# A change to a kernel

A Trainium2 kernel in raw Bass. Each change is traced through the code before it is run; then its result is given, and at the end why.

## The inputs

From the reference program:

~~~python
kernel_name = 'mk_gnn_ffn_d2_gnn_r8_821e35'
~~~

The reference program's inputs, by name, type and shape:

~~~text
x: float32 [6250, 256]
src: int32 [106250]
dst: int32 [106250]
edge_attr_64: float32 [106250, 64]
L0_gnn_W: float32 [256, 256]
L0_gnn_att_src: float32 [4, 64]
L0_gnn_att_dst: float32 [4, 64]
L0_gnn_bias: float32 [256]
L0_ffn_router_w1: float32 [256, 128]
L0_ffn_router_b1: float32 [128]
L0_ffn_router_w2: float32 [128, 6]
L0_ffn_router_b2: float32 [6]
L0_ffn_expert_w1: float32 [6, 256, 256]
L0_ffn_expert_b1: float32 [6, 256]
L0_ffn_expert_w2: float32 [6, 256, 256]
L0_ffn_expert_b2: float32 [6, 256]
L0_ffn_expert_w3: float32 [6, 256, 256]
L0_ffn_expert_b3: float32 [6, 256]
L1_gnn_W1: float32 [256, 320]
L1_gnn_W2: float32 [256, 256]
L1_gnn_att_l: float32 [1, 256]
L1_gnn_att_r: float32 [1, 256]
L1_gnn_bias: float32 [256]
L1_ffn_Wr: float32 [256, 8]
L1_ffn_br: float32 [8]
L1_ffn_W1: float32 [8, 256, 256]
L1_ffn_b1: float32 [8, 256]
L1_ffn_g1: float32 [8, 256]
L1_ffn_be1: float32 [8, 256]
L1_ffn_m1: float32 [8, 256]
L1_ffn_v1: float32 [8, 256]
L1_ffn_W2: float32 [8, 256, 256]
L1_ffn_b2: float32 [8, 256]
L1_ffn_g2: float32 [8, 256]
L1_ffn_be2: float32 [8, 256]
L1_ffn_m2: float32 [8, 256]
L1_ffn_v2: float32 [8, 256]
L1_ffn_Wo: float32 [8, 256, 256]
L1_ffn_bo: float32 [8, 256]
~~~

## The kernel

This version passes the check below. Parts that the changes do not touch are left out, as marked.

~~~python
from contextlib import ExitStack
import numpy as np
import concourse.bass as bass
from concourse import mybir
F32 = mybir.dt.float32
I32 = mybir.dt.int32
BF16 = mybir.dt.bfloat16
ALU = mybir.AluOpType
ACT = mybir.ActivationFunctionType
AX = mybir.AxisListType
P = 128
N = 6250
D = 256
TN = 125
NT = N // TN
E = 106250
EP = 125
EC = E // EP
C = 2
UE = P * C
UNITS = (E + (UE - 1) * NT) // UE
U = 8
SU = (UNITS + U - 1) // U
Q = U * C
CP = 4
V = Q // CP
LOG_UE = 8
EPAD = E + UE
KU = 4
SHIFT = 16384
AE = 64
RING = 3
LAG = 5
CUTS = (slice(0, 112), slice(112, 125))
ND = len(CUTS) * 16
# ... lines 36 to 52 left out
def build(nc, a, out):
    ctx = ExitStack()
    with ctx:
        def sb(name, shape, dt=F32, scope=ctx):
            return scope.enter_context(nc.sbuf_tensor(name, shape, dt))
        sems = {}
        stage = [0]
        def S(name):
            if name not in sems:
                sems[name] = nc.alloc_semaphore(name=f"{name}_{stage[0]}")
            return sems[name]
# ... lines 64 to 68 left out
        def after(eng, name, count):
            if not isinstance(count, int) or count > 0:
                eng.wait_ge(S(name), count)
        def held(eng, name):
            eng.sem_inc(S(name), 1)
        def copy(out_, in_):
# ... lines 75 to 81 stand in the diff
        xs_d = nc.dram_tensor("expert_in", [N, D], F32).ap()
        router_d = nc.dram_tensor("router_rows", [EXPERTS[1], D], F32).ap()
        y_d = nc.dram_tensor("expert_out", [XTILES * XT, D], F32).ap()
        rows_d = [nc.dram_tensor(f"rows{l}", [N + 1, HEADS[l] * (D // HEADS[l] + 1)], F32).ap() for l in (0, 1)]
        X = sb("X", [TN, NT, D])
        ident = sb("ident", [P, P])
        iota_b = sb("iota_b", [P, P], BF16)
        nid = sb("nid", [P, NT])
        ones = sb("ones", [P, P])
# ... lines 91 to 98 stand in the diff
        fresh = sb("fresh", [P, KU * P])
        ue_bc = sb("ue_bc", [EP, AE])
        def paced(eng, slot, total, ring, head, tail):
# ... lines 102 to 110 left out
        def late(i, k):
            return not isinstance(i, int) or i >= k
        def xtile(t):
            return X[:, bass.ds(t, 1), :].rearrange("p o d -> p (o d)")
        def rows(l, acc, pos_i, share, pre, sc):
            H = HEADS[l]
            DH = D // H
            W = DH + 1
            HW = H * W
# ... lines 120 to 129 left out
            bias = sb(p + "bias", [TN, D], F32, sc)
            if l == 0:
                att = sb(p + "att", [P, 2, D], F32, sc)
                prod = sb(p + "prod", [P, 2, 2, D], F32, sc)
                src_t = sb("src_t", [EP, EC], I32, sc)
                dst_t = sb("dst_t", [EP, EC], I32, sc)
# ... lines 136 to 144 stand in the diff
                pad_row = sb("pad_row", [1, HW], F32, sc)
                below = sb("below", [NT, EC], F32, sc)
                int_col = sb("int_col", [P, 1], I32, sc)
                col = sb("col", [P, 1], F32, sc)
                whole = sb("whole", [EP, NT], F32, sc)
                whole_n = sb("whole_n", [EP, NT], F32, sc)
                torn = sb("torn", [EP, NT], F32, sc)
                part = sb("part", [NT, 2], F32, sc)
                part_d = sb("part_d", [NT, NT], F32, sc)
                int_n = sb("int_n", [P, P], I32, sc)
# ... lines 155 to 195 left out
            with nc.Block() as block:
                @block.sync
                def _(sp):
# ... lines 199 to 201 left out
                    if l == 0:
                        for c in CUTS:
                            sp.dma_start(dst_t[c, :], a["dst"].rearrange("(p c) -> p c", p=EP)[c]).then_inc(S("dst_in"), 16)
                        for i in range(4):
                            load_x(i, i)
                        for c in CUTS:
                            sp.dma_start(src_t[c, :], a["src"].rearrange("(p c) -> p c", p=EP)[c]).then_inc(S("src_in"), 16)
# ... lines 209 to 212 left out
                        sp.dma_start(attr[:, :, :], a["L1_gnn_att_r"].rearrange("z (o p) -> p o z", p=P), allow_slow_non_contiguous=True).then_inc(S(p + "w"), 16)
                    sp.dma_start(bias[:, :], a[f"L{l}_gnn_bias"].rearrange("(o d) -> o d", o=1).broadcast_to([TN, D])).then_inc(S(p + "bias"), 16)
# ... lines 215 to 221 stand in the diff
                    else:
                        for q, nm in enumerate(names):
# ... lines 224 to 228 left out
                    def slot(i, r, t):
                        if l == 0 and (not isinstance(i, int) or i + 4 < NG):
                            sp.wait_ge(S(p + f"x_in{r}"), t * ND + ND)
                            held(sp, p + "x_seen")
                            load_x(i + 4, r)
                        if grouped(i, 2):
                            sp.wait_ge(S(p + "evac"), i - 1)
                            held(sp, p + "evac_seen")
                            from_ = acc[:, bass.ds((i - 2) * GT * HW, GT * HW)].rearrange("p (u w) -> p u w", u=GT) if l == 0 else T[:, r % 2, :, :]
                            for c in CUTS:
                                sp.dma_start(rows_d[l][bass.ds((i - 2) * GN, GN), :].rearrange("(u p) w -> p u w", p=TN)[c], from_[c]).then_inc(S(p + f"row_out{r % 2}"), 16)
                    if l == 0:
# ... lines 241 to 246 left out
                            for r in range(4):
                                slot(it * 4 + (4 + r), r, it + 1)
# ... lines 249 to 263 stand in the diff
                        sp.wait_ge(S("ewrT"), 1)
                        sp.dma_start(router_d, ewrT[:, :]).then_inc(S("router_out"), 16)
# ... lines 266 to 268 left out
                    sp.wait_ge(S(p + "row_out0"), ND * ((NG + 1) // 2))
                    sp.wait_ge(S(p + "row_out1"), ND * (NG // 2))
                    held(sp, p + "rows_stored")
                @block.gpsimd
                def _(pool):
                    if l == 0:
                        nc.gpsimd.memset(ident[:, :], 0.0).then_inc(S("ident_zero"), 1)
# ... lines 276 to 280 left out
                        nc.gpsimd.iota(int_u[:, :], pattern=[[1, KU]], base=0, channel_multiplier=KU).then_inc(S("iotas"), 1)
                        pool.wait_ge(S("ident_zero"), 1)
                        nc.gpsimd.affine_select(out=ident[:, :], in_=ident[:, :], compare_op=ALU.not_equal, fill=1.0,
                                                base=0, pattern=[[-1, P]], channel_multiplier=1)
                        nc.gpsimd.memset(eps_ln[:, :], LN_EPS)
                        nc.gpsimd.memset(eps_bn[:, :], BN_EPS)
# ... lines 287 to 295 stand in the diff
                        nc.gpsimd.memset(pad_pack[:, :, 1:2].bitcast(F32), -1.0).then_inc(S("pads_set"), 1)
                        pool.wait_ge(S(p + "bias"), 16)
                        def slot(i, r, t):
                            if grouped(i, 1):
                                pool.wait_ge(S(p + "xn"), i)
                                held(pool, p + "xn_seen_pool")
                                xt = X[:, bass.ds((i - 1) * GT, GT), :]
                                nc.gpsimd.tensor_tensor(xt, xt, bias[:, :].unsqueeze(1).broadcast_to([TN, GT, D]), ALU.add).then_inc(S(p + "shifted"), 1)
# ... lines 304 to 313 left out
                def _(pe):
                    if l == 0:
# ... lines 316 to 322 left out
                        nc.tensor.matmul(bank[6][0:NT, 0:EC - 512], torn[:, :], dstz[:, 512:EC], start=True, stop=True).then_inc(S("row_picked"), 1)
# ... lines 324 to 364 left out
                def _(act):
# ... lines 366 to 374 left out
                    def slot(i, r, t):
                        if grouped(i, 1):
# ... lines 377 to 379 left out
                            nc.scalar.copy(xnT[:, (r - 1) % 2, :, :], bank[(r - 1) % 2][:, :].rearrange("p (k n) -> p k n", k=2)[:, :, 0:GN]).then_inc(S(p + "xnT"), 1)
                        if grouped(i, 0):
                            act.wait_ge(S(p + "ag"), i * GT + GT)
                            nc.scalar.activation(sd[:, r, :], ag[:, r, :, 1], ACT.Sqrt, bias=eps_ln[0:TN, :]).then_inc(S(p + "sd"), 1)
                        if grouped(i, 2):
                            act.wait_ge(S(p + "row_mm"), i - 1)
                            if l == 1 and late(i, 4):
                                act.wait_ge(S(p + f"row_out{r % 2}"), (t * 2 + r // 2 - 1) * ND)
# ... lines 388 to 393 left out
                        if l == 1 and isinstance(i, int) and i == 3:
                            act.wait_ge(S("etab_mm"), 1)
                            nc.scalar.copy(ewrT[:, :], bank[3][0:NX, 0:2 * P]).then_inc(S("ewrT"), 1)
# ... lines 397 to 406 left out
                def _(v):
                    if l == 0:
# ... lines 409 to 418 left out
                        nc.vector.tensor_copy(attl_b[:, :, :], attl[:, :, :].broadcast_to([P, 2, EP])).then_inc(S("attl_b"), 1)
                        v.wait_ge(S("dst_in"), ND)
                        nc.vector.tensor_scalar(dstz[:, :], dst_t[:, :], float(-SHIFT), None, ALU.add).then_inc(S("dstz"), 1)
                        v.wait_ge(S("bound"), 2)
                        v.wait_ge(S("dstz"), 1)
                        nc.vector.tensor_scalar(whole[:, :], bound[0:EP, :], dstz[:, EC - 1:EC], None, ALU.is_gt).then_inc(S("whole"), 1)
                        v.wait_ge(S("whole"), 1)
                        nc.vector.scalar_tensor_tensor(torn[:, :], bound[0:EP, :], dstz[:, 0:1], whole[:, :], ALU.is_gt, ALU.subtract).then_inc(S("torn"), 1)
                        nc.vector.tensor_scalar(whole_n[:, :], whole[:, :], float(EC), None, ALU.mult).then_inc(S("whole"), 1)
# ... lines 428 to 444 left out
                    if l == 1:
                        v.wait_ge(S(p + "bias"), 16)
# ... lines 447 to 451 left out
                    def torn_rows():
# ... lines 453 to 458 left out
                        nc.vector.tensor_scalar(part_d[:, :], ident[0:NT, 0:NT], part[:, 0:1], None, ALU.mult).then_inc(S("part_d"), 1)
# ... lines 460 to 483 left out
                    def slot(i, r, t):
                        r1 = (r - 1) % 4
                        if grouped(i, 0):
                            if l == 0:
                                v.wait_ge(S(p + f"x_in{r}"), t * ND + ND)
# ... lines 489 to 501 left out
                        if grouped(i, 1):
                            v.wait_ge(S(p + "sd"), i)
                            nc.vector.reciprocal(rs[:, r1, :], sd[:, r1, :]).then_inc(S(p + "rs"), 1)
# ... lines 505 to 525 left out
                        if l == 1 and grouped(i, 1):
# ... lines 527 to 529 left out
                            nc.vector.tensor_tensor(xt, xt, bias[:, :].unsqueeze(1).broadcast_to([TN, GT, D]), ALU.add)
                        if l == 0 and isinstance(i, int) and i == 0:
                            torn_rows()
                        if l == 0 and isinstance(i, int) and i == 1:
                            tile_units()
                        if l == 0 and isinstance(i, int) and i == 2:
                            unit_table()
# ... lines 537 to 547 stand in the diff
                        for q in range(2):
                            o = 5 * q
                            nc.vector.reciprocal(sc_c[:, q, :, :], sc_c[:, q, :, :]).then_inc(S("bn_step"), 1)
                            nc.vector.tensor_tensor(bi_c[:, q, :, :], etab[:, :, o, :], etab[:, :, o + 3, :], ALU.subtract)
                            v.wait_ge(S("bn_step"), 3 * q + 1)
                            nc.vector.tensor_tensor(sc_c[:, q, :, :], sc_c[:, q, :, :], etab[:, :, o + 1, :], ALU.mult).then_inc(S("bn_step"), 1)
                            v.wait_ge(S("bn_step"), 3 * q + 2)
                            nc.vector.tensor_tensor(bi_c[:, q, :, :], bi_c[:, q, :, :], sc_c[:, q, :, :], ALU.mult).then_inc(S("bn_step"), 1)
                            v.wait_ge(S("bn_step"), 3 * q + 3)
# ... lines 557 to 563 stand in the diff
        def attention(l, acc, sc):
            H = HEADS[l]
            DH = D // H
            W = DH + 1
            HW = H * W
            slope = SLOPES[l]
            p = f"g{l}_"
            QH = Q * H
            KT = 2 if l == 0 else 1
            KM = KT + 2
            K3 = C + 1
# ... lines 575 to 581 stand in the diff
                M = sb(p + "M", [P, MR, CP, TN], F32, sc)
            G = sb(p + "G", [P, RING, Q, HW], F32, sc)
            MB_row = sb(p + "MB", [P, RING, Q * TN + (P - TN)], F32 if l == 0 else BF16, sc)
            MB = MB_row[:, :, 0:Q * TN].rearrange("p r (q n) -> p r q n", n=TN)
            MT = sb(p + "MT", [TN, MR, CP, P], BF16, sc)
            mt_d = sb(p + "mt_d", [TN, 2, CP, P], BF16, sc)
            dloc = sb(p + "dloc", [P, RING, Q, H], F32, sc)
            LT = sb(p + "LT", [QH, P], F32, sc)
            NEQ = sb(p + "NEQ", [QH, P + 1], F32, sc)
            FB = sb(p + "FB", [QH, P], F32, sc)
            RUN = LT
            SEL = FB
            RS = sb(p + "RS", [P, 3, Q, H], BF16, sc)
# ... lines 595 to 611 left out
            rowT_ps = bank[0][0:QH, 0:2 * P]
# ... lines 613 to 618 left out
            def hot(r, q):
                row = MB_row[:, r, q * TN:q * TN + P]
# ... lines 621 to 626 left out
            def has(i, lag):
                return not isinstance(i, int) or lag <= i < SU + lag
            def filled(t, r, k, n):
                return (t + 1 - (k - r + RING - 1) // RING) * n
            def packs(t, r):
                return (t if r == 0 else t + 1) * 16 * U
            def turn(r, k, v_):
                return ((r - k) % RING * V + v_) % MR
            def scaled_acc(k, i, u):
                return (i - k) * NA + own.index(u) + 1
# ... lines 637 to 645 stand in the diff
                            held(sp, p + "rows_seen")
                            after(sp, p + "dloc", i - (RING - 1))
                            held(sp, p + "dloc_seen")
# ... lines 649 to 675 stand in the diff
                    def slot(i, r, t):
                        if not has(i, 0):
                            return
                        if i:
                            pool.wait_ge(S(p + f"pack_in{r}"), packs(t, r))
                        if isinstance(i, int) and i == RING - 1:
                            pool.wait_ge(S(p + "tab"), 6)
                        for u in range(U):
                            if late(i, RING):
                                after(pool, p + "summed", i * U - U * RING + (u + 1))
                            if i == 0:
                                pool.wait_ge(S(p + f"first_pack{u}"), 16)
                            held(pool, p + "pool_seen")
                            for q in range(u * C, (u + 1) * C):
                                nc.gpsimd.indirect_dma_start(G[:, r, q, :], None, rows_d[l],
                                                             bass.IndirectOffsetOnAxis(ap=pack[:, r, q, 0:1], axis=0)).then_inc(S(p + f"rows_in{r}"), 16)
                    run(pool, slot)
                @block.tensor
                def _(pe):
                    def slot(i, r, t):
                        r1 = (r - 1) % RING
                        one = has(i, 1)
                        def spread(v_):
# ... lines 699 to 709 stand in the diff
                            rk = (r - k) % RING
                            if u % 2 == 0:
                                pe.wait_ge(S(p + "scaled"), i * V - k * V + (u // 2 + 1))
                            if u >= 3 or late(i, k + 1):
                                after(pe, p + "acc", i * U - k * U + (u - 2))
                            for c in range(C):
                                q = u * C + c
                                left = MB[:, rk, q, :] if l == 0 else M[:, turn(r, k, u // 2), q % CP, :]
                                mm_ = nc.tensor.matmul(sum_bank(r, k, u)[0:TN, 0:HW], left, G[:, rk, q, :], start=(c == 0), stop=(c == C - 1))
                            mm_.then_inc(S(p + "summed"), 1)
                        if one:
                            if l == 0:
                                pe.wait_ge(S(p + f"rows_in{r1}"), filled(t, r, 1, 16 * Q))
# ... lines 723 to 731 left out
                            nc.tensor.transpose(rowT_ps[:, P:2 * P], dloc[:, r1, :, :].rearrange("p q h -> p (q h)"), ident[:, :]).then_inc(S(p + "rowT"), 1)
# ... lines 733 to 738 left out
                        if one:
# ... lines 740 to 742 left out
                            nc.tensor.transpose(selT_ps[:, QH:2 * QH], NEQ[:, 1:P + 1], ident[0:QH, 0:QH]).then_inc(S(p + "selT"), 1)
                        sums(2, 0)
                        if one:
                            pe.wait_ge(S(p + "MB"), i * V)
# ... lines 747 to 749 left out
                            for q in range(Q):
                                mm_ = nc.tensor.matmul(V_ps[:, q * 3 * H:(q + 1) * 3 * H], hot(r1, q), RS[:, :, q, :], start=True, stop=True)
                            mm_.then_inc(S(p + "V"), 1)
# ... lines 753 to 756 left out
                        if one:
                            pe.wait_ge(S(p + "rhs"), i)
                            pe.wait_ge(S(p + "MT"), i * V)
                            if late(i, 2):
                                after(pe, p + "xs", i - 1)
                            for q in range(Q):
                                mm_ = nc.tensor.matmul(Xe_ps[:, q * 6 * H:(q + 1) * 6 * H], MT[:, turn(r, 1, q // CP), q % CP, :],
                                                       rhs[:, q // C, :, 0:KM:KM - 1, :], start=True, stop=True)
                            mm_.then_inc(S(p + "Xe"), 1)
# ... lines 766 to 768 left out
                def _(act):
                    tile_regs = [[act.alloc_register(f"{p}atile{k}_{u}") for u in range(U)] for k in range(RING)]
                    def slot(i, r, t):
                        r1, r2 = (r - 1) % RING, (r - 2) % RING
                        one, two = has(i, 1), has(i, 2)
                        def place(v_):
                            if not one:
                                return
# ... lines 777 to 787 stand in the diff
                            act.wait_ge(S(p + "mt_abs"), i * V - V + (v_ + 1))
                            if late(i, 3 if v_ < 2 else 2):
                                after(act, p + "Xe", i - 2 if v_ < 2 else i - 1)
                            nc.scalar.activation(MT[:, turn(r, 1, v_), :, :], mt_d[:, v_ % 2, :, :], ACT.Relu, bias=ones[0:TN, 0:1], scale=-1.0).then_inc(S(p + "MT"), 1)
                        def lower(k, u):
                            if u not in own or not has(i, k):
                                return
                            rk = (r - k) % RING
                            j = act.snap(tile_regs[rk][u], min_val=0, max_val=NT - 1)
                            if u == own[0]:
                                act.wait_ge(S(p + "c1"), i - k + 1)
                            if u or late(i, k + 1):
                                after(act, p + "acc", i * U - k * U + u)
# ... lines 801 to 804 left out
                        if one:
                            act.reg_load(tile_regs[r1], unit_j[0:1, bass.ds(i * U - U, U)])
                            act.wait_ge(S(p + "rowT"), i)
# ... lines 808 to 813 stand in the diff
                                nc.scalar.activation(G[:, r2, :, :].rearrange("p q (h w) -> p q h w", h=H)[:, :, :, DH], te[:, :, :], ACT.Exp)
                            nc.scalar.activation(w_ps, te[:, :, :], ACT.Exp).then_inc(S(p + "w"), 1)
# ... lines 816 to 820 left out
                        if one:
# ... lines 822 to 824 left out
                            nc.scalar.copy(RS[:, 0:2, :, :].rearrange("p k q h -> p (k q h)"), selT_ps).then_inc(S(p + "RS_hi"), 1)
# ... lines 826 to 847 left out
                        if one:
                            act.wait_ge(S(p + "delta"), i)
                            if late(i, RING + 1):
                                after(act, p + "acc", i * U - U * RING)
                            nc.scalar.activation(c1[:, r1, :, :], delta[:, :, :], ACT.Exp).then_inc(S(p + "c1"), 1)
# ... lines 853 to 858 stand in the diff
                    nc.vector.memset(SB[:, :, :], -BIG)
                    v.wait_ge(S(p + "SA_set"), 1)
# ... lines 861 to 873 left out
                    nc.vector.tensor_tensor(tabr[:, :, :, :], tabf[:, :, :, :], tab[:, :, 0, :, :], ALU.subtract).then_inc(S(p + "tab"), 1)
# ... lines 875 to 877 left out
                    nc.vector.tensor_tensor(tab[:, :, 2, :, :], tabr[:, :, :, :], tab[:, :, 1, :, :], ALU.subtract).then_inc(S(p + "tab"), 1)
# ... lines 879 to 882 left out
                    def slot(i, r, t):
                        r1, r2 = (r - 1) % RING, (r - 2) % RING
# ... lines 885 to 920 left out
                        def incidence(v_):
# ... lines 922 to 930 left out
                            nc.vector.tensor_tensor(MB[:, r, at, :], iota_b[:, 0:TN].unsqueeze(1).broadcast_to([P, CP, TN]),
                                                    dloc[:, r, at, 0:1].broadcast_to([P, CP, TN]), ALU.is_equal).then_inc(S(p + "MB"), 1)
                        if two:
                            v.reg_load(tile_regs[r2], unit_j[0:1, bass.ds(i * U - 2 * U, U)])
                        if one and l == 1:
                            v.wait_ge(S(p + f"rows_in{r1}"), filled(t, r, 1, 16 * Q))
                            v.wait_ge(S(p + f"q_in{r1}"), filled(t, r, 1, 16 * U))
                            nc.vector.tensor_tensor(b[:, r1, :, :], G[:, r1, :, DH:W], qe[:, r1, :].unsqueeze(2), ALU.add).then_inc(S(p + "b"), 1)
                        if cur:
                            if i == 0:
                                for u in range(U):
                                    v.wait_ge(S(p + f"first_pack{u}"), 16)
                            else:
                                v.wait_ge(S(p + f"pack_in{r}"), packs(t, r))
                            if late(i, RING):
                                after(v, p + "rowT", i - RING + 1)
                            nc.vector.tensor_tensor(dloc[:, r, :, :].rearrange("p (u c) h -> p u c h", u=U),
                                                    pack[:, r, :, 1:2].bitcast(F32).rearrange("p (u c) o -> p u c o", u=U).broadcast_to([P, U, C, H]),
                                                    ubase[:, bass.ds(i * U, U)].unsqueeze(2).unsqueeze(3).broadcast_to([P, U, C, H]),
                                                    ALU.subtract).then_inc(S(p + "dloc"), 1)
# ... lines 951 to 958 left out
                        if one:
                            v.wait_ge(S(p + "LT"), i)
                            if late(i, 2):
                                after(v, p + "selT", i - 1)
                            nc.vector.tensor_tensor(NEQ[:, 1:P], LT[:, 1:P], LT[:, 0:P - 1], ALU.not_equal).then_inc(S(p + "NEQ"), 1)
# ... lines 964 to 969 left out
                        if two:
                            v.wait_ge(S(p + "le"), i - 1)
                            nc.vector.tensor_tensor(te[:, :, :], le, xs[:, :, 1, :], ALU.subtract).then_inc(S(p + "te"), 1)
                        if one:
                            v.wait_ge(S(p + "FB"), i)
                            nc.vector.tensor_tensor_scan(RUN[:, :], FB[:, :], rowT_ps[:, 0:P], 0.0, ALU.add, ALU.max).then_inc(S(p + "RUN"), 1)
                            v.wait_ge(S(p + "RUN"), i)
                            nc.vector.tensor_tensor(SEL[:, :], RUN[:, :], NEQ[:, 1:P + 1], ALU.mult).then_inc(S(p + "SEL"), 1)
                        scale(0)
                        merge(3, 4)
                        merge(3, 5)
                        if one:
                            v.wait_ge(S(p + "RS_hi"), i)
                            nc.vector.tensor_tensor(RS[:, 2, :, :].rearrange("p q h -> p (q h)"), selT_ps[:, 0:QH], RS[:, 0, :, :].rearrange("p q h -> p (q h)"),
                                                    ALU.subtract).then_inc(S(p + "RS"), 1)
# ... lines 985 to 1001 left out
                        if one:
                            v.wait_ge(S(p + "V"), i)
# ... lines 1004 to 1020 left out
                            nc.vector.tensor_tensor(zz[:, :, :, :], units(SO)[:, :, 0:K3:C, :], adz[:, :, 0:1, :].broadcast_to([TN, U, 2, H]), ALU.add).then_inc(S(p + "zz"), 1)
# ... lines 1022 to 1029 left out
                            nc.vector.tensor_tensor(mres[:, :, :, :], lk[:, :, :, :], rhs[:, :, 0, KT:KM, :], ALU.subtract).then_inc(S(p + "mres"), 1)
                            if late(i, 2):
                                after(v, p + "c1", i - 1)
                            nc.vector.tensor_tensor(delta[:, :, :], lk[:, :, 0, :], lk[:, :, 1, :], ALU.subtract).then_inc(S(p + "delta"), 1)
# ... lines 1034 to 1036 left out
                            nc.vector.tensor_tensor(rhs[:, :, 2, KT:KM, :], mres[:, :, :, :], rhs[:, :, 1, KT:KM, :], ALU.subtract).then_inc(S(p + "rhs"), 1)
# ... lines 1038 to 1047 left out
        def dense_experts(acc, pre, sc):
# ... lines 1049 to 1051 left out
            FIRST, STATIC, EACH = 2, 6, 4
# ... lines 1053 to 1083 left out
            with nc.Block() as block:
                @block.sync
                def _(sp):
# ... lines 1087 to 1096 left out
                    def slot(i, r, t):
                        if late(i, 1):
                            sp.wait_ge(S(p + "group"), i)
                            held(sp, p + "group_seen")
                            for c in CUTS:
                                sp.dma_start(out_v[c, bass.ds((i - 1) * GT, GT), :], X[c, bass.ds((i - 1) * GT, GT), :]).then_inc(S("out_done"), 16)
                    run(sp, slot)
                    slot(NG, NG % 2, NG // 2)
                    sp.wait_ge(S("out_done"), ND * NG)
                @block.tensor
                def _(pe):
# ... lines 1108 to 1142 left out
                    def slot(i, r, t):
                        for e in range(NX):
                            d = (e - 1) % NX
                            j = i if e else i - 1
                            if e or late(i, 1):
                                layer2(j, i * NX + e - 1, d)
                            layer1(i, r, e)
                            if e or late(i, 1):
                                layer3(j, i * NX + e - 1, d)
                            if follows(i):
                                if e == 4:
                                    turn(i + 1, 1 - r)
# ... lines 1155 to 1159 left out
                def _(act):
                    def turned(g, r):
                        act.wait_ge(S(p + "xT"), g + 1)
                        nc.scalar.copy(xnT[:, r, :, :], bank[6][:, :].rearrange("p (k n) -> p k n", k=2)[:, :, 0:GN]).then_inc(S(p + "xnT"), 1)
# ... lines 1164 to 1166 left out
                    def relu(q, i, n, e):
# ... lines 1168 to 1172 left out
                        for m in range(2):
                            ins = nc.scalar.activation((h1 if q == 0 else h2[:, e % 2, :, :])[:, m, :], bank[2 * q + m][:, 0:GN], ACT.Relu,
                                                       bias=bi_c[:, q, m, e:e + 1], scale=sc_c[:, q, m, e:e + 1])
                        ins.then_inc(S(p + f"h{q + 1}"), 1)
                    def slot(i, r, t):
                        for e in range(NX):
                            if e or late(i, 1):
                                relu(1, i if e else i - 1, i * NX + e - 1, (e - 1) % NX)
                            relu(0, i, i * NX + e, e)
                            if isinstance(i, int) and i == 0 and e == 1:
                                weigh(0)
                            if follows(i):
                                if e == 4:
                                    turned(i + 1, 1 - r)
                                if e == 5:
                                    weigh(i + 1)
# ... lines 1189 to 1191 left out
                    nc.scalar.activation(std[:, :], mv[:, 0:GT, 1], ACT.Sqrt, bias=eps_ln[0:TN, :]).then_inc(S(p + "std"), 1)
# ... lines 1193 to 1196 left out
                def _(v):
# ... lines 1198 to 1245 left out
                    def shares(g, r):
# ... lines 1247 to 1251 left out
                        nc.vector.tensor_tensor(lg[:, :, :], lg[:, :, :], lmax[:, :, :].broadcast_to([TN, GT, NX]), ALU.subtract).then_inc(S(p + "lowered"), 1)
# ... lines 1253 to 1280 left out
                    def slot(i, r, t):
                        early = isinstance(i, int) and i < STATIC
                        lo = FIRST + i * EACH if early else 0
# ... lines 1284 to 1316 left out
                    v.wait_ge(S(p + "wrb_in"), ND)
# ... lines 1318 to 1321 left out
                    v.wait_ge(S(p + "bo_in"), ND)
# ... lines 1323 to 1326 left out
        def route(acc, wts, biases, lg, sc):
            NX = EXPERTS[0]
            H = HEADS[0]
            DH = D // H
            W = DH + 1
            HW = H * W
# ... lines 1333 to 1350 left out
            with nc.Block() as block:
                @block.sync
                def _(sp):
                    def slot(i, r, t):
                        if grouped(i, 1):
                            sp.wait_ge(S(p + "xn"), i)
                            held(sp, p + "xn_seen")
                            for c in CUTS:
                                sp.dma_start(xs_d[bass.ds((i - 1) * GN, GN), :].rearrange("(u p) d -> p u d", p=TN)[c], xn[c, (r - 1) % 4, :, :]).then_inc(S(p + f"xs_out{(r - 1) % 4}"), 16)
# ... lines 1360 to 1364 left out
                    for k in range(4):
                        sp.wait_ge(S(p + f"xs_out{k}"), ND * ((NG + 3 - k) // 4))
                    sp.wait_ge(S(p + "experts_in"), 16 * 7)
                @block.tensor
                def _(pe):
# ... lines 1370 to 1373 left out
                    def slot(i, r, t):
                        r1, r2 = (r - 1) % 2, r % 2
                        if grouped(i, 3):
                            pe.wait_ge(S(p + "rhT"), i - 2)
                            if late(i, 5):
                                pe.wait_ge(S(p + "lg"), i - 4)
                            for u in range(GT):
                                mm = nc.tensor.matmul(bank[4 + r1][0:TN, u * 16:u * 16 + NX], rhT[:, r1, u * TN:(u + 1) * TN], wr2[:, :], start=True, stop=True)
                            mm.then_inc(S(p + "lg_mm"), 1)
                        if grouped(i, 2):
                            pe.wait_ge(S(p + "xnT"), i - 1)
                            if late(i, 4):
                                pe.wait_ge(S(p + "rhT"), i - 3)
                            for k in range(2):
                                mm = nc.tensor.matmul(bank[2 + r2][:, 0:GN], wr[:, k, :], xnT[:, r2, k, :], start=(k == 0), stop=(k == 1))
                            mm.then_inc(S(p + "rh_mm"), 1)
                        if grouped(i, 1):
                            pe.wait_ge(S(p + "xn"), i)
                            if late(i, 3):
                                pe.wait_ge(S(p + "xnT"), i - 2)
                            for u in range(GT):
                                for k in range(2):
                                    mm = nc.tensor.transpose(bank[r1][:, k * 256 + u * TN:k * 256 + (u + 1) * TN], xn[:, (r - 1) % 4, u, k * P:(k + 1) * P], ident[0:TN, 0:TN])
                            mm.then_inc(S(p + "xT"), 1)
                    run(pe, slot)
                @block.scalar
                def _(act):
# ... lines 1401 to 1409 left out
                    def slot(i, r, t):
                        r1, r2 = (r - 1) % 2, r % 2
                        if grouped(i, 2):
                            act.wait_ge(S(p + "rh_mm"), i - 1)
                            if late(i, 4):
                                act.wait_ge(S(p + "lg_mm"), i - 3)
                            nc.scalar.activation(rhT[:, r2, :], bank[2 + r2][:, 0:GN], ACT.Relu, bias=br1[:, :]).then_inc(S(p + "rhT"), 1)
                        if grouped(i, 1):
                            act.wait_ge(S(p + "xT"), i)
                            if late(i, 3):
                                act.wait_ge(S(p + "rh_mm"), i - 2)
                            nc.scalar.copy(xnT[:, r1, :, :], bank[r1][:, :].rearrange("p (k n) -> p k n", k=2)[:, :, 0:GN]).then_inc(S(p + "xnT"), 1)
                        if grouped(i, 0):
                            act.wait_ge(S(p + "ag"), i * GT + GT)
                            nc.scalar.activation(sd[:, r, :], ag[:, r, :, 1], ACT.Sqrt, bias=eps_ln[0:TN, :]).then_inc(S(p + "sd"), 1)
                    run(act, slot)
                @block.vector
                def _(v):
# ... lines 1428 to 1433 left out
                    def slot(i, r, t):
                        r1 = (r - 1) % 4
# ... lines 1436 to 1474 left out
        def sort(lg, pos_i, share, ids, tile_e, sc):
# ... lines 1476 to 1478 left out
            before = sb(p + "before", [TN, NX, NX], F32, sc)
# ... lines 1480 to 1499 left out
            lo_i = sb(p + "lo_i", [TN, NT, 2], I32, sc)
            lo = sb(p + "lo", [TN, NT * 2], F32, sc)
# ... lines 1502 to 1511 left out
            with nc.Block() as block:
                @block.gpsimd
                def _(pool):
# ... lines 1515 to 1527 left out
                def _(act):
# ... lines 1529 to 1533 left out
                def _(pe):
# ... lines 1535 to 1547 left out
                def _(v):
# ... lines 1549 to 1620 left out
        def picked_experts(acc, wts, biases, ids, tile_e, sc):
# ... lines 1622 to 1639 left out
            def has(i, lag):
                return not isinstance(i, int) or lag <= i < XTILES + lag
            def late(i, k):
                return not isinstance(i, int) or i >= k
# ... lines 1644 to 1648 left out
            with nc.Block() as block:
                @block.sync
                def _(sp):
                    def slot(i, r, t):
                        if not isinstance(i, int) or i < NE:
                            if late(i, ER):
                                sp.wait_ge(S(p + "q_mul"), i - ER + 1)
                            for c in CUTS:
                                sp.dma_start(ea_t[c, i % ER, :, :], ea_v[c, bass.ds(i * EB, EB), :]).then_inc(S(p + f"ea_in{i % ER}"), 16)
                        if has(i, 3):
                            sp.wait_ge(S(p + "y"), i - 2)
                            held(sp, p + "y_seen")
                            sp.dma_start(y_d[bass.ds((i - 3) * XT, XT), :].rearrange("(u p) d -> p u d", p=P), y[:, (r - 3) % 2, :, :]).then_inc(S(p + f"y_out{(r - 3) % 2}"), 16)
# ... lines 1662 to 1669 left out
                def _(pool):
# ... lines 1671 to 1677 left out
                def _(pe):
# ... lines 1679 to 1725 left out
                def _(act):
                    e_regs = [act.alloc_register(f"{p}act_e{k}") for k in range(4)]
                    def slot(i, r, t):
                        if has(i, 0):
                            act.reg_load(e_regs[r], tile_e[0:1, bass.ds(i, 1)])
                            act.wait_ge(S(p + "turned"), i + 1)
                            if late(i, 2):
                                act.wait_ge(S(p + "h1_mm"), i - 1)
                            nc.scalar.copy(xT[:, r % 2, :, :], bank[r % 2][:, :].rearrange("p (k n) -> p k n", k=2)).then_inc(S(p + "xT"), 1)
                        for q in range(2):
                            if has(i, q + 1):
                                e = act.snap(e_regs[(r - q - 1) % 4], min_val=0, max_val=NX - 1)
                                act.wait_ge(S(p + f"h{q + 1}_mm"), i - q)
                                if late(i, q + 3):
                                    act.wait_ge(S(p + ("h2_mm", "y_mm")[q]), i - q - 2)
                                held(act, p + "mm_seen")
                                for m in range(2):
                                    ins = nc.scalar.activation((h1, h2)[q][:, (r - q - 1) % 2, m, :], half(2 + 2 * q + (r - q - 1) % 2, m), ACT.Relu,
                                                               bias=biases[:, m, q, bass.ds(e, 1)])
                                ins.then_inc(S(p + f"h{q + 1}"), 1)
                    run(act, slot)
                @block.vector
                def _(v):
# ... lines 1749 to 1824 left out
~~~

## The check

Each version is built for the chip and then run in the instruction-level simulator with its race detector on. The run must end, and the outputs must be finite and agree with the reference within bounds. A version can fail by a data race, a semaphore race, a deadlock, NaN or inf, wrong values, a read of memory that it has not written, or a refusal by the build. The simulator fills memory that was never written with NaN and refuses most reads of bytes that still belong to an earlier tile. The race detector takes semaphore waits and drains, with what follows from them, as order. Queue order serves between TensorE's matmuls and transposes, except in the row-tile case below; on another engine it does not order a compute instruction's write after an earlier compute instruction's read, whatever the distance. It also counts as data races, when nothing orders them, two engines on one PSUM bank and 32-partition quadrant, reads included; two matmuls from different row tiles of one tiling mode into one bank and quadrant; and two Pool instructions in which different Q7 cores both read or both write the same 16 partitions, the cores being counted from each operand's start partition. A wait on an engine's compute instruction covers its earlier compute instructions. Most reads of SBUF or PSUM bytes last written under another tensor's name are refused, padding included.

## Change 1, to the kernel above

~~~diff
--- before.py
+++ after.py
@@ -75,7 +75,6 @@
             return nc.vector.tensor_scalar(out_, in_, 1.0, None, ALU.mult)
         bank = [ctx.enter_context(nc.psum_tensor(f"bank{k}", [P, 512], F32)) for k in range(8)]
         pack_d = nc.dram_tensor("edge_pack", [EPAD, 2], I32).ap()
-        dst_d = nc.dram_tensor("edge_dst", [2, EPAD], BF16).ap()
         ubase_d = nc.dram_tensor("unit_base", [KU * P], F32).ap()
         q_d = nc.dram_tensor("edge_q", [EPAD], F32).ap()
         unit_d = nc.dram_tensor("unit_table", [KU * P, 2], I32).ap()
@@ -91,8 +90,7 @@
         unit_i = sb("unit_i", [1, KU * P], I32)
         ubase = sb("ubase", [P, KU * P])
         unit_j = sb("unit_j", [1, KU * P], I32)
-        unode = sb("unode", [P, KU * P])
-        ones_bf = sb("ones_bf", [2, TN], BF16)
+        minus_n = sb("minus_n", [P, 1])
         eps_ln = sb("eps_ln", [P, 1])
         eps_bn = sb("eps_bn", [P, 1])
         ad = [sb(f"ad{l}", [TN, NT * HEADS[l]]) for l in (0, 1)]
@@ -136,9 +134,6 @@
                 dstz = sb("dstz", [EP, EC], F32, sc)
                 pack_t = sb("pack_t", [EP, EC, 2], I32, sc)
                 pad_pack = sb("pad_pack", [P, C, 2], I32, sc)
-                pad_hl = sb("pad_hl", [P, 2, C], BF16, sc)
-                lo_i = sb("lo_i", [EP, EC], I32, sc)
-                hl = sb("hl", [EP, 2, EC], BF16, sc)
                 base = sb("base", [P, NT], F32, sc)
                 ub = sb("ub", [P, KU], F32, sc)
                 pad_q = sb("pad_q", [P, C], F32, sc)
@@ -215,7 +210,6 @@
                     if l == 0:
                         sp.wait_ge(S("pads_set"), 1)
                         sp.dma_start(pack_d[E:EPAD, :].rearrange("(p c) k -> p c k", p=P), pad_pack[:, :, :]).then_inc(S("pad_out"), 16)
-                        sp.dma_start(dst_d[:, E:EPAD].rearrange("k (p c) -> p k c", p=P), pad_hl[:, :, :]).then_inc(S("pad_out"), 16)
                         for k in (0, 1):
                             sp.dma_start(rows_d[k][N:N + 1, :], pad_row[:, 0:HEADS[k] * (D // HEADS[k] + 1)]).then_inc(S("pad_out"), 16)
                         sp.dma_start(q_d[E:EPAD].rearrange("(p c) -> p c", p=P), pad_q[:, :]).then_inc(S("pad_out"), 16)
@@ -249,15 +243,14 @@
                         sp.wait_ge(S("pack_made"), 1)
                         for c in CUTS:
                             sp.dma_start(pack_d[0:E, :].rearrange("(p c) k -> p c k", p=EP)[c], pack_t[c, :, :]).then_inc(S("pack_out"), 16)
-                            sp.dma_start(dst_d[:, 0:E].rearrange("k (p c) -> p k c", p=EP)[c], hl[c, :, :]).then_inc(S("pack_out"), 16)
                         sp.wait_ge(S("unit_out"), 32)
                         sp.dma_start(ubase[:, :], ubase_d.rearrange("(o u) -> o u", o=1).broadcast_to([P, KU * P])).then_inc(S("ubase_in"), 16)
                         sp.dma_start(unit_j[:, :], unit_d.rearrange("(o u) t -> o u t", o=1)[:, :, 1], allow_slow_non_contiguous=True).then_inc(S("unit_in"), 16)
                         sp.dma_start(unit_i[:, :], unit_d.rearrange("(o u) t -> o u t", o=1)[:, :, 0], allow_slow_non_contiguous=True).then_inc(S("unit_in"), 16)
                         for i in range(NG - 5, NG + 2):
                             slot(i, i % 4, i // 4)
-                        sp.wait_ge(S("pad_out"), 80)
-                        sp.wait_ge(S("pack_out"), 2 * ND)
+                        sp.wait_ge(S("pad_out"), 64)
+                        sp.wait_ge(S("pack_out"), ND)
                         sp.wait_ge(S("unit_in"), 32)
                     else:
                         run(sp, slot)
@@ -287,9 +280,6 @@
                         nc.gpsimd.memset(ones[:, :], 1.0)
                         nc.gpsimd.memset(zeros[:, :], 0.0)
                         nc.gpsimd.memset(ptr[:, 0:1], 0.0).then_inc(S("fills"), 1)
-                        nc.gpsimd.memset(pad_hl[:, 0, :], -1.0)
-                        nc.gpsimd.memset(pad_hl[:, 1, :], 0.0)
-                        nc.gpsimd.memset(ones_bf[:, :], 1.0)
                         nc.gpsimd.memset(pad_q[:, :], 0.0)
                         nc.gpsimd.memset(pad_row[:, :], 0.0)
                         nc.gpsimd.memset(pad_pack[:, :, 0:1], N)
@@ -537,11 +527,7 @@
                         if l == 0 and isinstance(i, int) and i == 3:
                             v.wait_ge(S("src_in"), ND)
                             nc.vector.tensor_copy(pack_t[:, :, 0], src_t[:, :])
-                            nc.vector.tensor_copy(pack_t[:, :, 1].bitcast(F32), dst_t[:, :])
-                            nc.vector.tensor_scalar(lo_i[:, :], dst_t[:, :], P - 1, None, ALU.bitwise_and).then_inc(S("lo"), 1)
-                            v.wait_ge(S("lo"), 1)
-                            nc.vector.tensor_copy(hl[:, 1, :], lo_i[:, :])
-                            nc.vector.tensor_tensor(hl[:, 0, :], dst_t[:, :], lo_i[:, :], ALU.subtract).then_inc(S("pack_made"), 1)
+                            nc.vector.tensor_copy(pack_t[:, :, 1].bitcast(F32), dst_t[:, :]).then_inc(S("pack_made"), 1)
                     run(v, slot)
                     if l == 1:
                         v.wait_ge(S("bn_std"), 1)
@@ -557,7 +543,7 @@
                             nc.vector.tensor_tensor(bi_c[:, q, :, :], bi_c[:, q, :, :], etab[:, :, o + 2, :], ALU.add)
                     if l == 0:
                         v.wait_ge(S("ubase_in"), 16)
-                        nc.vector.tensor_scalar(unode[:, :], ubase[:, :], nid[:, 0:1], -1.0, ALU.add, ALU.mult)
+                        nc.vector.tensor_scalar(minus_n[:, :], nid[:, 0:1], -1.0, None, ALU.mult)
                         nc.vector.memset(fresh[:, 0:1], 1.0)
                         step(nc.vector.tensor_tensor(fresh[:, 1:KU * P], ubase[:, 1:KU * P], ubase[:, 0:KU * P - 1], ALU.not_equal))
                         nc.vector.tensor_scalar(fresh[:, :], fresh[:, :], -0.5, 2.0 * BIG, ALU.add, ALU.mult)
@@ -575,7 +561,8 @@
             own = [u for u in range(U) if u not in FUSED[l]]
             NA = len(own)
             pack = sb(p + "pack", [P, RING, Q, 2], I32, sc)
-            drow = sb(p + "drow", [2, U, UE], BF16, sc)
+            LTb = sb(p + "LTb", [QH, P], BF16, sc)
+            pick_row = sb(p + "pick_row", [QH, QH], BF16, sc)
             if l == 1:
                 qe = sb(p + "qe", [P, RING, Q], F32, sc)
                 b = sb(p + "b", [P, RING, Q, H], F32, sc)
@@ -637,9 +624,9 @@
             with nc.Block() as block:
                 @block.sync
                 def _(sp):
-                    regs = [[sp.alloc_register(f"{p}start{k}_{u}") for u in range(U)] for k in range(2)]
-                    def slot(i, r, t):
-                        if not has(i, 0) and not has(i, 1):
+                    regs = [sp.alloc_register(f"{p}start{u}") for u in range(U)]
+                    def slot(i, r, t):
+                        if not has(i, 0):
                             return
                         if late(i, RING):
                             after(sp, p + f"rows_in{r}", filled(t, r, RING, 16 * Q))
@@ -649,27 +636,17 @@
                         if l == 1 and late(i, RING):
                             after(sp, p + "b", i - (RING - 1))
                             held(sp, p + "slot_seen")
-                        if has(i, 0):
-                            sp.reg_load(regs[0], unit_i[0:1, bass.ds(i * U, U)])
+                        sp.reg_load(regs, unit_i[0:1, bass.ds(i * U, U)])
+                        for u in range(U):
+                            s = sp.snap(regs[u], min_val=0, max_val=E)
+                            landed = S(p + f"first_pack{u}") if i == 0 else S(p + f"pack_in{r}")
+                            sp.dma_start(pack[:, r, u * C:(u + 1) * C, :],
+                                         pack_d[bass.ds(s, UE), :].rearrange("(p c) k -> p c k", p=P)).then_inc(landed, 16)
+                        if l == 1:
                             for u in range(U):
-                                s = sp.snap(regs[0][u], min_val=0, max_val=E)
-                                landed = S(p + f"first_pack{u}") if i == 0 else S(p + f"pack_in{r}")
-                                sp.dma_start(pack[:, r, u * C:(u + 1) * C, :],
-                                             pack_d[bass.ds(s, UE), :].rearrange("(p c) k -> p c k", p=P)).then_inc(landed, 16)
-                            if l == 1:
-                                for u in range(U):
-                                    s = sp.snap(regs[0][u], min_val=0, max_val=E)
-                                    sp.dma_start(qe[:, r, u * C:(u + 1) * C],
-                                                 q_d[bass.ds(s, UE)].rearrange("(p c) -> p c", p=P)).then_inc(S(p + f"q_in{r}"), 16)
-                        if has(i, 1):
-                            sp.reg_load(regs[1], unit_i[0:1, bass.ds(i * U - U, U)])
-                            for u in range(U):
-                                s = sp.snap(regs[1][u], min_val=0, max_val=E)
-                                v_ = u // 2
-                                if u % 2 == 0 and late(i, 2):
-                                    after(sp, p + "spread", i * V - 2 * V + (v_ + 1))
-                                    held(sp, p + "spread_seen")
-                                sp.dma_start(drow[:, u, :], dst_d[:, bass.ds(s, UE)]).then_inc(S(p + f"drow_in{(r - 1) % RING}"), 16)
+                                s = sp.snap(regs[u], min_val=0, max_val=E)
+                                sp.dma_start(qe[:, r, u * C:(u + 1) * C],
+                                             q_d[bass.ds(s, UE)].rearrange("(p c) -> p c", p=P)).then_inc(S(p + f"q_in{r}"), 16)
                     run(sp, slot)
                 @block.gpsimd
                 def _(pool):
@@ -699,11 +676,16 @@
                             if not one:
                                 return
                             if v_ == 0:
-                                pe.wait_ge(S(p + f"drow_in{r1}"), filled(t, r, 1, 16 * U))
+                                pe.wait_ge(S(p + "LTb"), i)
+                            if isinstance(i, int) and i == 1 and v_ == 0:
+                                pe.wait_ge(S(p + "pick_row"), 1)
                             if v_ >= 2 or late(i, 2):
                                 after(pe, p + "mt_abs", i * V - V + (v_ - 1))
-                            nc.tensor.matmul(bank[2 + v_ % 2][0:TN, :], ones_bf[:, :], drow[:, 2 * v_:2 * v_ + 2, :].rearrange("k u e -> k (u e)"),
-                                             start=True, stop=True).then_inc(S(p + "spread"), 1)
+                            for k in range(CP):
+                                row = (v_ * CP + k) * H
+                                mm_ = nc.tensor.matmul(bank[2 + v_ % 2][0:TN, k * P:(k + 1) * P], pick_row[:, row:row + 1].broadcast_to([QH, TN]), LTb[:, :],
+                                                       start=True, stop=True)
+                            mm_.then_inc(S(p + "spread"), 1)
                         def sums(k, u):
                             if not has(i, k):
                                 return
@@ -777,11 +759,8 @@
                             act.wait_ge(S(p + "spread"), i * V - V + (v_ + 1))
                             if v_ >= 2 or late(i, 2):
                                 after(act, p + "MT", i * V - V + (v_ - 1))
-                            for k in range(2):
-                                ins = nc.scalar.activation(mt_d[:, v_ % 2, k * C:(k + 1) * C, :],
-                                                           bank[2 + v_ % 2][0:TN, k * UE:(k + 1) * UE].rearrange("p (e c) -> p c e", c=C), ACT.Abs,
-                                                           bias=unode[0:TN, bass.ds(i * U - U + (2 * v_ + k), 1)])
-                            ins.then_inc(S(p + "mt_abs"), 1)
+                            nc.scalar.activation(mt_d[:, v_ % 2, :, :], bank[2 + v_ % 2][0:TN, :].rearrange("p (q e) -> p q e", q=CP), ACT.Abs,
+                                                 bias=minus_n[0:TN, :]).then_inc(S(p + "mt_abs"), 1)
                         def hit(v_):
                             if not one:
                                 return
@@ -808,6 +787,9 @@
                             if late(i, 2):
                                 after(act, p + "SEL", i - 1)
                             nc.scalar.copy(LT[:, :], rowT_ps[:, P:2 * P]).then_inc(S(p + "LT"), 1)
+                            if late(i, 2):
+                                act.wait_ge(S(p + "spread"), i * V - V)
+                            nc.scalar.copy(LTb[:, :], rowT_ps[:, P:2 * P]).then_inc(S(p + "LTb"), 1)
                         if two:
                             act.wait_ge(S(p + "te"), i - 1)
                             if l == 0:
@@ -853,6 +835,7 @@
                     run(act, slot)
                 @block.vector
                 def _(v):
+                    nc.vector.tensor_copy(pick_row[:, :], ident[0:QH, 0:QH]).then_inc(S(p + "pick_row"), 1)
                     nc.vector.memset(NEQ[:, :], 1.0)
                     nc.vector.memset(MB_row[:, :, Q * TN:], 0.0)
                     nc.vector.memset(SA[:, :, :], 0.0).then_inc(S(p + "SA_set"), 1)
~~~

### Trace

1. Hunks in order.
- h1: DRAM `dst_d` removed.
- h2: `unode`, `ones_bf` removed; new `minus_n` [128,1] fp32.
- h3: `pad_hl`, `lo_i`, `hl` removed.
- h4: one DMA on `pad_out` removed.
- h5: the `hl` stores on `pack_out` removed; waits become `pad_out` 64 and `pack_out` ND.
- h6: three Pool memsets removed.
- h7: the `lo`/`hl` block removed; `pack_made` moves to the second `tensor_copy`.
- h8: `minus_n` written in place of `unode`.
- h9: `drow` removed; new bf16 `LTb` [QH,128] and `pick_row` [QH,QH].
- h10, h11: the sync slot keeps one register set; `drow` loads, `drow_in` and `spread_seen` go.
- h12: `spread` waits on `LTb` and `pick_row`, and issues 4 matmuls into `bank[2 + v_ % 2]`.
- h13: `place` is one Abs activation with bias `minus_n`.
- h14: new ScalarE copy `rowT_ps[:, P:2*P]` (bank 0) to `LTb`.
- h15: VectorE copy `ident` to `pick_row`.

2. Constants. UE=256, Q=16, V=4, CP=4, ND=32. UNITS=(106250+255·50)//256=464, SU=58. QH=16·H; `HEADS` is left out.

3. DMA counts (h4, h5). `pad_out` now takes `pack_d`, two `rows_d` rows and `q_d`: 4·16=64, equal to the wait. `pack_out` takes two CUTS DMAs: 32=ND. Both counts agree.

4. `pack_made` (h7). The increment rides on the last copy, and a wait on an engine's compute instruction covers its earlier compute ones, so the `pack_t[:, :, 0]` copy is covered. The removed wait `lo` guarded only `lo_i`. `dst_t` was waited on earlier by `v.wait_ge(S("dst_in"), ND)`. The memsets of h6 carried no increment; `pads_set` stays on the last memset.

5. `minus_n` (h8). It is written on VectorE after the `ubase_in` wait, from `nid[:, 0:1]`, in the `rows` block at l==0. It is read in the later `attention` block over [0:125], all written under that name. The ordering between blocks is in left-out lines.

6. Sync slot (h10, h11). Slots i=0..57 run. At i=3, r=0, `rows_in0`, `dloc` ≥1 and (l=1) `b` ≥1 are still waited on before `pack`/`qe` slot 0 is overwritten. The removed `spread` wait guarded only `drow`. No wait on `drow_in` remains among the printed lines.

7. Values (h12, h13). `rowT_ps[:, P:2P]` is the transpose of `dloc` "(q h)", so row q·H holds dloc[:, q, 0]. `pick_row[:, row]` broadcast over 125 columns selects that row: out[n,e]=LTb[q·H,e]. Old value: |dst − ubase − nid|. New value: |dloc − nid|, with dloc = dst − ubase, the same quantity. Could bf16 rounding make a false hit? Integers to 256 in magnitude are exact, and larger ones round to magnitudes ≥256, outside 0..124. The old "(e c)" layout is edge p·C+c, which is pack[p, u·C+c]; q=v_·4+k matches `mt_d[.., k, ..]`. Largest row: 15·H < QH. The values agree.

8. Operand legality. Both matmul operands are bf16 in SBUF from partition 0, K=QH, M=125, N=128. Outputs are fp32, columns k·128..k·128+127, up to 511, in one bank. Each has start=True on disjoint columns and nothing accumulates; the Trainium skill page "PSUM — Partial Sum Buffer" states that this flag clears bits and leaves data. The Trainium skill does not say whether a zero-step stationary operand is accepted, so a build refusal stays possible. `pick_row` is written once before `pe.wait_ge(S(p + "pick_row"), 1)` at i=1, v_=0.

9. `LTb` write against its readers. `spread` gains 4 per slot from i=1, giving 4i after slot i. Before the copy at slot i, ScalarE waits for `i * V - V`: i=2 needs 4, i=30 needs 116, i=58 needs 228, each the full count of slot i−1. TensorE waits `LTb` ≥ i before reading. The SBUF side is ordered both ways. `mt_abs` still gains one per `place`, so its counts stand.

10. Deadlock? TensorE `spread(0)` at slot i needs `LTb` ≥ i, which needs `rowT` ≥ i, incremented by the transpose at line 732. The calls of `spread` are left out; if one preceded that transpose the queues would lock. ScalarE's new wait refers only to slot i−1, which cannot close a cycle.

11. Bank 0, the new read. `rowT_ps = bank[0][0:QH, 0:2 * P]`. ScalarE at slot i:
`nc.scalar.copy(LT[:, :], rowT_ps[:, P:2 * P]).then_inc(S(p + "LT"), 1)`, then the new `nc.scalar.copy(LTb[:, :], rowT_ps[:, P:2 * P])`.
VectorE at slot i reads the same bank and partitions: `tensor_tensor_scan(RUN[:, :], FB[:, :], rowT_ps[:, 0:P], ...)`. The same skill page warns that two engines in one bank and quadrant collide even at disjoint columns, reads against reads, and the check counts this as a race. Is the scan ordered against the new copy?

12. Scan after the copy? The printed waits ahead of the scan are `LT` ≥ i, `selT` ≥ i−1, `le` ≥ i−1 (when `two`) and `FB` ≥ i. `LT` ≥ i orders the old copy before the scan, but it fires one instruction before the `LTb` copy, so it does not cover it. `selT` ≥ i−1 belongs to the previous slot. At i=1, `two` is false and `late(1, 2)` is false, leaving `LT` ≥ 1 and `FB` ≥ 1. No VectorE line waits on `LTb`. The writer of `FB` and of `le` is left out (lines 964–969). The printed ScalarE order puts the `te` wait and the exponentials directly after the copies, and no printed ScalarE line increments `FB`.

13. Copy after the scan? The copy's waits are `rowT` ≥ i, `SEL` ≥ i−1 and `spread` ≥ 4i−4, all satisfied before the slot-i scan. None follows from `RUN` ≥ i. On the printed lines the two reads of bank 0, quadrant 0, are unordered from i=1: VectorE passes `LT` ≥ 1, computes `NEQ`, and may scan while ScalarE still reads bank 0.

14. A later writer of bank 0. The slot i+1 transposes come after `spread` of slot i on TensorE, which waited `LTb` ≥ i, so that overwrite is covered. `selT_ps` and its bank are left out.

15. Weighing. Counts, values, `LTb` and `pick_row` ordering close. The remaining fault is the ScalarE read of bank 0 placed after the `LT` increment, unordered on the printed lines with VectorE's scan of the same bank and quadrant, first at i=1 of layer 0. An unseen ScalarE increment of `FB` could close it, and a refusal of the broadcast stationary operand would come earlier, but neither is shown. The forecast is a data race on PSUM bank 0.

Verdict before the run: it fails with a data race (chance of passing: 36 in 100).

### Result

The version failed with a data race.

~~~text
PsumBankConflict: PSUM bank conflict (core 0): DVE READ(bank0) and the earlier Activation READ(bank0) both use PSUM bank 0, partitions 0-31, and nothing orders them: the earlier instruction is Activation instruction #158 and engine DVE is only synchronized with Activation instructions through #157.
Prior Instruction I-14182 : ACT TensorCopy out=[dt.bfloat16@g0_LTb_set:[[128, 64], [1, 128]]] in=[dt.float32@bank0_set+128:[[512, 64], [1, 128]]]  update:S[g0_LTb_1]++1
Current Instruction I-20761 : DVE TensorScalarPtr wait:S[g0_FB_1]>=1 out=[dt.float32@g0_LT_set:[[128, 64], [1, 128]]] in=[dt.float32@g0_FB_set:[[128, 64], [1, 128]], 0, dt.float32@bank0_set:[[512, 64], [1, 128]]] op0=AluOpType.add reverse0=False op1=AluOpType.max reverse1=False apply_transpose=False is_tensor_scalar_addr=False is_scalar_tensor_tensor=True is_tensor_tensor_scan=True negate_second_output=False  update:S[g0_RUN_1]++1
~~~

## Trying a fix

Steps 11 to 13 found it: Activation #158, writing `LTb`, and the scan (wait `g0_FB_1` >= 1) share bank 0; DVE is synchronized only through #157, likely the `LT` copy. Both bank reads must precede the `LT` increment, a wait the scan already follows.

~~~diff
--- before.py
+++ after.py
@@ -787,8 +787,8 @@
                             if late(i, 2):
                                 after(act, p + "SEL", i - 1)
-                            nc.scalar.copy(LT[:, :], rowT_ps[:, P:2 * P]).then_inc(S(p + "LT"), 1)
                             if late(i, 2):
                                 act.wait_ge(S(p + "spread"), i * V - V)
                             nc.scalar.copy(LTb[:, :], rowT_ps[:, P:2 * P]).then_inc(S(p + "LTb"), 1)
+                            nc.scalar.copy(LT[:, :], rowT_ps[:, P:2 * P]).then_inc(S(p + "LT"), 1)
                         if two:
                             act.wait_ge(S(p + "te"), i - 1)
~~~

With `LTb` copied first, `LT` >= i covers both bank 0 reads, and the kept `SEL` >= i - 1 wait puts the earlier scan before both. Counts and space are unchanged. The `spread` wait now precedes `LT`, but it asks only for slot i - 1, so no cycle is added. The remaining risk is a later race that this first failure hid, in left-out lines or in layer 1. Chance of passing: 85 in 100.

The patched version passed the check.

The run confirms that `LT` ≥ i now covers the `LTb` copy too; the patched version was not run on a chip. The patch cures the fault and keeps the whole change. It gives up the overlap of the `LTb` copy with VectorE's `NEQ`, which waits on `LT`. "Both bank reads must precede the `LT` increment" is too strong: a `v.wait_ge(S(p + "LTb"), i)` before the scan would order the pair too (not run).

## Why change 1 failed

The deciding rule: two engines may not use one bank and 32-partition quadrant unordered, reads included. The check states it, and the Trainium skill, "PSUM — Partial Sum Buffer", agrees: such reads by ScalarE and VectorE collide. Before the change the `LT` copy was the last printed ScalarE read of `rowT_ps`, and `v.wait_ge(S(p + "LT"), i)` covered it. On a chip the run could end with a collision error or wrong data when the reads overlap.

The trace in hindsight. Steps 11 to 13 decided it. Step 12's list of printed waits is incomplete: it leaves out those of the `dloc` part of the slot, such as `pack_in` at i=1 and `rowT` from i=3. None of them follows from the slot's `LTb` copy. Step 12 rested on left-out lines for `FB`; the message settles that its wait does not cover the copy. Step 8's doubt is settled for the build only: the broadcast `pick_row` operand was accepted, which says nothing about the chip. Step 10's deadlock doubt is eased by the patched version, whose TensorE lines are the same and whose run ended. Step 14 left the bank of `selT_ps` open; in the patched version `NEQ`, through `LT`, comes after the `LTb` copy as well, so a `selT` transpose that follows `NEQ` is ordered after that read. Step 5 also rested on left-out block ordering.

To carry over. When a second PSUM read is added after the instruction whose increment released the bank, list every other engine that touches that bank and quadrant, and check that each of its accesses is ordered either before or after the new read, even for reads of different columns. An access meant to come later needs a wait that covers the new last reader, not only the earlier one.
